# One-hot matrices of the second and third message-passing layers moved from the Vector engine to the Scalar engine

A Trainium2 kernel in raw Bass, reviewed for correctness before it was run.

## The reference

~~~python
import numpy as np
import jax
import jax.numpy as jnp
def _softmax(x, axis=-1):
    return jax.nn.softmax(x, axis=axis)
def _gelu(x):
    return jax.nn.gelu(x, approximate=True)
def _silu(x):
    return jax.nn.silu(x)
def _sigmoid(x):
    return jax.nn.sigmoid(x)
def _layernorm(x, axis=-1, eps=1e-05):
    m = jnp.mean(x, axis=axis, keepdims=True)
    v = jnp.var(x, axis=axis, keepdims=True)
    return (x - m) / jnp.sqrt(v + eps)
def _scatter_add(tgt, idx, src, axis=0):
    return tgt.at[idx].add(src)
def _segment_sum(src, seg, n):
    return jax.ops.segment_sum(src, seg, n)
kernel_name = 'mk_gnn_preln_d4_gnn_r16_d17c29'
def setup_inputs(seed: int=0):
    np.random.seed(seed)
    _w = jnp.asarray
    def _rec_inputs():
        import jax
        import jax.numpy as jnp
        _gk = jax.random.key(seed)
        x = -0.0003713 + 1 * jax.random.normal(jax.random.fold_in(_gk, 1), (6250, 256), jnp.float32)
        _s = jax.random.randint(jax.random.fold_in(_gk, 2), (50000,), 0, 6250, jnp.int32)
        _d = jax.random.randint(jax.random.fold_in(_gk, 3), (50000,), 0, 6250, jnp.int32)
        _loop = jnp.arange(6250, dtype=jnp.int32)
        src = jnp.concatenate([_s, _d, _loop])
        dst = jnp.concatenate([_d, _s, _loop])
        _o = jnp.argsort(dst, stable=True)
        src = src[_o]
        dst = dst[_o]
        edge_type_8 = jax.random.randint(jax.random.fold_in(_gk, 13), (106250,), 0, 8, jnp.int32)
        return (x, src, dst, edge_type_8)
    x, src, dst, edge_type_8 = _rec_inputs()
    def _L0_gnn_setup():
        import jax, jax.numpy as jnp
        import numpy as np
        N_NODES = 3125
        N_EDGES = 50000
        DIM = 256
        HEADS = 8
        DIM_OUT = 32
        key = jax.random.key(seed)
        ks = jax.random.split(key, 9)
        s = 1.0 / np.sqrt(DIM)
        inner = HEADS * DIM_OUT
        return {'x': jax.random.normal(ks[0], (N_NODES, DIM), dtype=jnp.float32), 'Wq': jax.random.uniform(ks[1], (DIM, inner), jnp.float32, -s, s), 'bq': jax.random.uniform(ks[2], (inner,), jnp.float32, -s, s), 'Wk': jax.random.uniform(ks[3], (DIM, inner), jnp.float32, -s, s), 'bk': jax.random.uniform(ks[4], (inner,), jnp.float32, -s, s), 'Wv': jax.random.uniform(ks[5], (DIM, inner), jnp.float32, -s, s), 'bv': jax.random.uniform(ks[6], (inner,), jnp.float32, -s, s), 'src': jax.random.randint(ks[7], (N_EDGES,), 0, N_NODES), 'dst': jax.random.randint(ks[8], (N_EDGES,), 0, N_NODES)}
    _L0_gnn_all = _L0_gnn_setup()
    _L0_gnn_in = {k: v for k, v in _L0_gnn_all.items() if k in ('Wq', 'bq', 'Wk', 'bk', 'Wv', 'bv')}
    del _L0_gnn_all
    def _L1_gnn_setup():
        import jax, jax.numpy as jnp
        import numpy as np
        N = 3125
        DIM = 256
        E = 50000
        def _srgnn_conv(x, W, b, src, dst, num_nodes):
            xl = x @ W.T + b
            msgs = xl[src]
            agg = jax.ops.segment_sum(msgs, dst, num_segments=num_nodes)
            cnt = jax.ops.segment_sum(jnp.ones((src.shape[0],), x.dtype), dst, num_segments=num_nodes)
            return agg / jnp.maximum(cnt, 1.0)[:, None]
        key = jax.random.key(seed)
        ks = jax.random.split(key, 11)
        stdv = 1.0 / np.sqrt(DIM)
        u = lambda k, shape: jax.random.uniform(k, shape, jnp.float32, -stdv, stdv)
        hidden = jax.random.normal(ks[0], (N, DIM), jnp.float32)
        edge_index = jax.random.randint(ks[1], (2, E), 0, N, jnp.int64)
        return {'hidden': hidden, 'edge_index': edge_index, 'W_in': u(ks[2], (DIM, DIM)), 'b_in': u(ks[3], (DIM,)), 'W_out': u(ks[4], (DIM, DIM)), 'b_out': u(ks[5], (DIM,)), 'W_ih': u(ks[6], (3 * DIM, 2 * DIM)), 'b_ih': u(ks[7], (3 * DIM,)), 'W_hh': u(ks[8], (3 * DIM, DIM)), 'b_hh': u(ks[9], (3 * DIM,))}
    _L1_gnn_all = _L1_gnn_setup()
    _L1_gnn_in = {k: v for k, v in _L1_gnn_all.items() if k in ('W_in', 'b_in', 'W_out', 'b_out', 'W_ih', 'b_ih', 'W_hh', 'b_hh')}
    del _L1_gnn_all
    def _L2_gnn_setup():
        import jax, jax.numpy as jnp
        import numpy as np
        N = 3125
        E = 50000
        DIN = 256
        DOUT = 256
        R = 8
        key = jax.random.key(seed)
        k1, k2, k3, k4, k5, k6 = jax.random.split(key, 6)
        h = jax.random.normal(k1, (N, DIN), dtype=jnp.float32)
        weight = jax.random.normal(k2, (R, DIN, DOUT), dtype=jnp.float32) * (1.0 / np.sqrt(DIN))
        sl_w = jax.random.normal(k3, (DOUT, DIN), dtype=jnp.float32) * (1.0 / np.sqrt(DIN))
        sl_b = jax.random.normal(k4, (DOUT,), dtype=jnp.float32) * 0.01
        edge_index = jax.random.randint(k5, (2, E), 0, N, dtype=jnp.int32)
        edge_type = jax.random.randint(k6, (E,), 0, R, dtype=jnp.int32)
        return {'h': h, 'weight': weight, 'sl_w': sl_w, 'sl_b': sl_b, 'edge_index': edge_index, 'edge_type': edge_type, 'num_nodes': N}
    _L2_gnn_all = _L2_gnn_setup()
    _L2_gnn_in = {k: v for k, v in _L2_gnn_all.items() if k in ('weight', 'sl_w', 'sl_b')}
    del _L2_gnn_all
    def _L3_gnn_setup():
        import jax, jax.numpy as jnp
        import numpy as np
        N_NODES = 6250
        N_EDGES = 100000
        D_IN = 256
        HEADS = 8
        D_HEAD = 32
        NEG_SLOPE = 0.2
        BN_EPS = 1e-05
        key = jax.random.key(seed)
        ks = jax.random.split(key, 8)
        x = jax.random.normal(ks[0], (N_NODES, D_IN), dtype=jnp.float32)
        edge_index = jax.random.randint(ks[1], (2, N_EDGES), 0, N_NODES, dtype=jnp.int32)
        W = jax.random.normal(ks[2], (D_IN, HEADS * D_HEAD), dtype=jnp.float32) / np.sqrt(D_IN)
        att_src = jax.random.normal(ks[3], (HEADS, D_HEAD), dtype=jnp.float32) / np.sqrt(D_HEAD)
        att_dst = jax.random.normal(ks[4], (HEADS, D_HEAD), dtype=jnp.float32) / np.sqrt(D_HEAD)
        bias = jax.random.normal(ks[5], (HEADS * D_HEAD,), dtype=jnp.float32) * 0.01
        gamma = jnp.ones((HEADS * D_HEAD,), dtype=jnp.float32)
        beta = jnp.zeros((HEADS * D_HEAD,), dtype=jnp.float32)
        return {'x': x, 'edge_index': edge_index, 'W': W, 'att_src': att_src, 'att_dst': att_dst, 'bias': bias, 'gamma': gamma, 'beta': beta}
    _L3_gnn_all = _L3_gnn_setup()
    _L3_gnn_in = {k: v for k, v in _L3_gnn_all.items() if k in ('W', 'att_src', 'att_dst', 'bias', 'gamma', 'beta')}
    del _L3_gnn_all
    return {'x': x, 'src': src, 'dst': dst, 'edge_type_8': edge_type_8, 'L0_gnn_Wq': _L0_gnn_in['Wq'], 'L0_gnn_bq': _L0_gnn_in['bq'], 'L0_gnn_Wk': _L0_gnn_in['Wk'], 'L0_gnn_bk': _L0_gnn_in['bk'], 'L0_gnn_Wv': _L0_gnn_in['Wv'], 'L0_gnn_bv': _L0_gnn_in['bv'], 'L1_gnn_W_in': _L1_gnn_in['W_in'], 'L1_gnn_b_in': _L1_gnn_in['b_in'], 'L1_gnn_W_out': _L1_gnn_in['W_out'], 'L1_gnn_b_out': _L1_gnn_in['b_out'], 'L1_gnn_W_ih': _L1_gnn_in['W_ih'], 'L1_gnn_b_ih': _L1_gnn_in['b_ih'], 'L1_gnn_W_hh': _L1_gnn_in['W_hh'], 'L1_gnn_b_hh': _L1_gnn_in['b_hh'], 'L2_gnn_weight': _L2_gnn_in['weight'], 'L2_gnn_sl_w': _L2_gnn_in['sl_w'], 'L2_gnn_sl_b': _L2_gnn_in['sl_b'], 'L3_gnn_W': _L3_gnn_in['W'], 'L3_gnn_att_src': _L3_gnn_in['att_src'], 'L3_gnn_att_dst': _L3_gnn_in['att_dst'], 'L3_gnn_bias': _L3_gnn_in['bias'], 'L3_gnn_gamma': _L3_gnn_in['gamma'], 'L3_gnn_beta': _L3_gnn_in['beta']}
def reference(x, src, dst, edge_type_8, L0_gnn_Wq, L0_gnn_bq, L0_gnn_Wk, L0_gnn_bk, L0_gnn_Wv, L0_gnn_bv, L1_gnn_W_in, L1_gnn_b_in, L1_gnn_W_out, L1_gnn_b_out, L1_gnn_W_ih, L1_gnn_b_ih, L1_gnn_W_hh, L1_gnn_b_hh, L2_gnn_weight, L2_gnn_sl_w, L2_gnn_sl_b, L3_gnn_W, L3_gnn_att_src, L3_gnn_att_dst, L3_gnn_bias, L3_gnn_gamma, L3_gnn_beta):
    import jax
    import jax.numpy as jnp
    def _L0_gnn_ref(x, Wq, bq, Wk, bk, Wv, bv, src, dst):
        import jax, jax.numpy as jnp
        import numpy as np
        N_NODES = 3125
        N_EDGES = 50000
        DIM = 256
        HEADS = 8
        DIM_OUT = 32
        n = x.shape[0]
        q = (x @ Wq + bq).reshape(n, HEADS, DIM_OUT)
        k = (x @ Wk + bk).reshape(n, HEADS, DIM_OUT)
        v = (x @ Wv + bv).reshape(n, HEADS, DIM_OUT)
        scores = jnp.einsum('ehd,ehd->eh', q[src], k[dst]) / jnp.sqrt(jnp.asarray(DIM_OUT, dtype=x.dtype))
        m = jax.ops.segment_max(scores, dst, num_segments=n)
        m = jnp.where(jnp.isfinite(m), m, 0.0)
        e = jnp.exp(scores - m[dst])
        z = jax.ops.segment_sum(e, dst, num_segments=n)
        p = e / jnp.maximum(z[dst], 1e-16)
        out = jax.ops.segment_sum(v[src] * p[:, :, None], dst, num_segments=n)
        return out.reshape(n, HEADS * DIM_OUT)
    def _L1_gnn_ref(hidden, edge_index, W_in, b_in, W_out, b_out, W_ih, b_ih, W_hh, b_hh):
        import jax, jax.numpy as jnp
        import numpy as np
        N = 3125
        DIM = 256
        E = 50000
        def _srgnn_conv(x, W, b, src, dst, num_nodes):
            xl = x @ W.T + b
            msgs = xl[src]
            agg = jax.ops.segment_sum(msgs, dst, num_segments=num_nodes)
            cnt = jax.ops.segment_sum(jnp.ones((src.shape[0],), x.dtype), dst, num_segments=num_nodes)
            return agg / jnp.maximum(cnt, 1.0)[:, None]
        src, dst = (edge_index[0], edge_index[1])
        n = hidden.shape[0]
        input_in = _srgnn_conv(hidden, W_in, b_in, src, dst, n)
        input_out = _srgnn_conv(hidden, W_out, b_out, dst, src, n)
        inputs = jnp.concatenate([input_in, input_out], axis=-1)
        gi = inputs @ W_ih.T + b_ih
        gh = hidden @ W_hh.T + b_hh
        i_r, i_i, i_n = jnp.split(gi, 3, axis=-1)
        h_r, h_i, h_n = jnp.split(gh, 3, axis=-1)
        reset_gate = jax.nn.sigmoid(i_r + h_r)
        input_gate = jax.nn.sigmoid(i_i + h_i)
        new_gate = jnp.tanh(i_n + reset_gate * h_n)
        return (1.0 - input_gate) * hidden + input_gate * new_gate
    def _L2_gnn_ref(h, weight, sl_w, sl_b, edge_index, edge_type, num_nodes):
        import jax, jax.numpy as jnp
        import numpy as np
        N = 3125
        E = 50000
        DIN = 256
        DOUT = 256
        R = 8
        src, dst = (edge_index[0], edge_index[1])
        hW = jnp.einsum('nd,rde->rne', h, weight)
        msg = hW[edge_type, src]
        m = jax.ops.segment_sum(msg, dst, num_segments=num_nodes)
        deg = jax.ops.segment_sum(jnp.ones_like(dst, dtype=h.dtype), dst, num_segments=num_nodes)
        deg = jnp.maximum(deg, 1.0)[:, None]
        return h @ sl_w.T + sl_b + m / deg
    def _L3_gnn_ref(x, edge_index, W, att_src, att_dst, bias, gamma, beta):
        import jax, jax.numpy as jnp
        import numpy as np
        N_NODES = 6250
        N_EDGES = 100000
        D_IN = 256
        HEADS = 8
        D_HEAD = 32
        NEG_SLOPE = 0.2
        BN_EPS = 1e-05
        N = x.shape[0]
        H, D = att_src.shape
        xh = (x @ W).reshape(N, H, D)
        a_src = jnp.einsum('nhd,hd->nh', xh, att_src)
        a_dst = jnp.einsum('nhd,hd->nh', xh, att_dst)
        loops = jnp.arange(N, dtype=edge_index.dtype)
        src = jnp.concatenate([edge_index[0], loops])
        dst = jnp.concatenate([edge_index[1], loops])
        e = jax.nn.leaky_relu(a_src[src] + a_dst[dst], NEG_SLOPE)
        m = jax.ops.segment_max(e, dst, num_segments=N)
        e = jnp.exp(e - m[dst])
        denom = jax.ops.segment_sum(e, dst, num_segments=N)
        alpha = e / denom[dst]
        msg = xh[src] * alpha[:, :, None]
        out = jax.ops.segment_sum(msg, dst, num_segments=N).reshape(N, H * D) + bias
        mean = jnp.mean(out, axis=0)
        var = jnp.var(out, axis=0)
        out = (out - mean) * jax.lax.rsqrt(var + BN_EPS) * gamma + beta
        return out + x
    edge_index = jnp.stack([src, dst])
    h = jnp.maximum(_layernorm(x, axis=-1), 0.0)
    x = x + _L0_gnn_ref(h, L0_gnn_Wq, L0_gnn_bq, L0_gnn_Wk, L0_gnn_bk, L0_gnn_Wv, L0_gnn_bv, src, dst)
    h = jnp.maximum(_layernorm(x, axis=-1), 0.0)
    x = x + _L1_gnn_ref(h, edge_index, L1_gnn_W_in, L1_gnn_b_in, L1_gnn_W_out, L1_gnn_b_out, L1_gnn_W_ih, L1_gnn_b_ih, L1_gnn_W_hh, L1_gnn_b_hh)
    h = jnp.maximum(_layernorm(x, axis=-1), 0.0)
    x = x + _L2_gnn_ref(h, L2_gnn_weight, L2_gnn_sl_w, L2_gnn_sl_b, edge_index, edge_type_8, 6250)
    h = jnp.maximum(_layernorm(x, axis=-1), 0.0)
    x = x + _L3_gnn_ref(h, edge_index, L3_gnn_W, L3_gnn_att_src, L3_gnn_att_dst, L3_gnn_bias, L3_gnn_gamma, L3_gnn_beta)
    return x
_drawn_inputs = setup_inputs
def setup_inputs(seed=0):
    import zlib
    import numpy as np
    out = dict(_drawn_inputs(seed))
    spreads = {'L3_gnn_gamma': (1.0, 0.2), 'L3_gnn_beta': (0.0, 0.1)}
    factors = {'L0_gnn_Wq': 4.43,
     'L0_gnn_bq': 8.0,
     'L0_gnn_Wk': 4.563,
     'L0_gnn_bk': 8.0,
     'L1_gnn_b_in': 8.0,
     'L1_gnn_b_out': 7.361,
     'L1_gnn_b_ih': 4.593,
     'L1_gnn_b_hh': 6.729,
     'L2_gnn_sl_b': 8.0,
     'L3_gnn_bias': 8.0}
    for name, (base, spread) in spreads.items():
        noise = np.random.default_rng([zlib.crc32(name.encode()), seed]).standard_normal(out[name].shape)
        drawn = base * np.exp(spread * noise) if base else spread * noise
        out[name] = jnp.asarray(drawn.astype(out[name].dtype))
    for name, factor in factors.items():
        out[name] = (out[name] * factor).astype(out[name].dtype)
    return out
~~~

## The kernel before

This version passed the check below.

Parts that the change does not touch are left out, as marked.

~~~python
from contextlib import ExitStack
import numpy as np
import concourse.bass as bass
from concourse import mybir
F32, I32, U8, BF16 = mybir.dt.float32, mybir.dt.int32, mybir.dt.uint8, mybir.dt.bfloat16
ALU, ACT, AX = mybir.AluOpType, mybir.ActivationFunctionType, mybir.AxisListType
DVE = mybir.EngineType.DVE
PE = mybir.EngineType.PE
P = 128
N, D, HEADS, DH, RELS, EDGES = 6250, 256, 8, 32, 8, 106250
TILES = 50
NP = TILES * P
COLS = 16 * -(-EDGES // (16 * P))
SLOTS = 880
GROUP = 8
RING = 16
HELD = 3 * GROUP
ITERS = SLOTS // RING
ACCW = D + HEADS
KHW = D + 1
SUMW = ACCW + HEADS
ROW = 2 * D + HEADS
BIG = 2.0 ** 126
HW = DH + 1
MIDS = 4 * D
ACC_AT = 16512
KH_AT = ACC_AT + 4 * TILES * SUMW
# ... lines 28 to 53 left out
def build(nc, ctx, a, out):
    def sb(name, shape, dt=F32):
        return ctx.enter_context(nc.sbuf_tensor(name, shape, dt))
    def sem(name):
        return ctx.enter_context(nc.semaphore(name))
    def dram(name, shape, dt=F32):
        return nc.dram_tensor(name, shape, dt).ap()
# ... lines 61 to 84 left out
    ADST_AT, ADSTW = KH_AT + 4 * adst_at, 3 * HEADS
# ... lines 86 to 106 left out
    psum = ctx.enter_context(nc.psum_tensor("psum", [P, 8, 512], F32))
# ... lines 108 to 121 left out
    KEYS, EROWS = 1024, P * COLS // 1024
    FIRST_K, LAST_K = 10, 17
    TILE_BIT, NODE_BIT = 24, 16
    MASKS = 4
    PROWS = P - EROWS
    PBLK = KEYS // P
    GROUPS = SLOTS // GROUP
    SORTED = (sum(range(1, FIRST_K + 1)) + sum(range(FIRST_K + 1, LAST_K + 1)) + LAST_K - FIRST_K) % 2
# ... lines 130 to 167 left out
    PHASES = LAST_K - FIRST_K
# ... lines 169 to 172 left out
    CONSTS = 10
# ... lines 174 to 194 left out
    BATCH, XBATCHES = 5, 4
    AHEAD = 14
    IN_MASKS, IN_MERGES = (24, 28, 32, 36, 40, 44), 26
# ... lines 198 to 233 left out
    def dense_scalar(act):
# ... lines 235 to 252 left out
        def normal(t):
# ... lines 254 to 257 left out
            s.activation(d_nb[t % 3], x_of(t), ACT.Identity, bias=d_shift[:, t:t + 1],
                         scale=d_rsd[:, t:t + 1]).then_inc(norm_ready, 1)
        def hidden(t):
            act.wait_ge(turn_ps, t + 1)
            if t >= 2:
                act.wait_ge(proj_ps, t - 1)
            s.activation(d_ht[t % 2], psum[:, 6, 0:D], ACT.Relu).then_inc(ht_ready, 1)
        def keep(t):
            act.wait_ge(qv_ps, t + 1)
            if t >= 3:
                act.wait_ge(qv_stored[t % 3], 16 * (t // 3))
            s.mul(d_qv[t % 3][:, 0:D], psum[:, 4 + t % 2, 0:D], scale_q)
            s.copy(heads_of(d_qv[t % 3][:, D:]), by_head(psum[:, 4 + t % 2, D:2 * D])).then_inc(b_ready, 1)
            act.wait_ge(proj_ps, t + 1)
            s.copy(kh3[:, t:t + 1, 0:D].rearrange("p a f -> p (a f)"), psum[:, 7, 0:D]).then_inc(key_sb, 1)
        for q in range(3):
            s.copy(ends_of(d_qv[q][:, D:]), ones[:, 0:HEADS])
# ... lines 275 to 292 left out
    def dense_tensor(pe):
# ... lines 294 to 309 left out
        for t in range(TILES):
# ... lines 311 to 320 left out
            yield t
    def tiles_behind(m, half):
        return 3 if half else int(m >= 2)
    def const_sync(sp):
        for to, name in ((first.u_dst, "dst"), (first.u_src, "src"), (first.u_typ, "typ")):
            sp.dma_start(to, a[name].rearrange("p c -> (p c)").rearrange("(r k) -> r k", k=KEYS)).then_inc(loaded, 16)
        sp.dma_start(bias_rest, a["b0"].to_broadcast([3, W0])).then_inc(loaded, 16)
        sp.dma_start(w0_rows.rearrange("p (k n) -> p k n", k=2), kmajor(a["w0"], 2)).then_inc(weights_sem, 16)
        for t in range(TILES):
# ... lines 330 to 336 left out
    def const_gpsimd(pool):
# ... lines 338 to 342 left out
        imprecise = dict(allow_small_or_imprecise_dtypes=True)
        g.iota(iota_row[:, :], [[1, P]], base=0, channel_multiplier=0, **imprecise).then_inc(consts, 1)
        g.iota(part_f, [[1, 1]], base=0, channel_multiplier=1, **imprecise).then_inc(consts, 1)
        g.iota(tile1_pad, [[1, PBLK]], base=1, channel_multiplier=PBLK, **imprecise).then_inc(consts, 1)
# ... lines 347 to 362 left out
    def split_bias(pool):
# ... lines 364 to 376 left out
        pool.wait_ge(bias_split, 10)
    def blocks(ap, d):
        return ap.rearrange("p (n w d) -> p n w d", w=2, d=d)
    def merge(c, to, of, d, flip=False, hi=None):
# ... lines 381 to 384 left out
        c.then(v.tensor_tensor(to_hi, hi, lo[:, :, ::-1] if flip else lo, ALU.max))
    def ps_cols(half):
        return psum[:, 2 * half:2 * half + 2, :].rearrange("p b c -> p (b c)")
    INVERSE_AT = (10, 22, 36, 50)
    def const_vector(dve):
# ... lines 390 to 394 left out
        for t in range(TILES - 1):
            if t >= MASKS:
                dve.wait_ge(mask_used, t - MASKS + 1)
            v.tensor_scalar(first.mask[t % MASKS], first.tile1_b, float(t + 1), None, ALU.is_equal).then_inc(mask_ready, 1)
            if t in (18, 30):
                dense_inverse(dve, c, (18, 30).index(t))
# ... lines 401 to 441 left out
        for k in range(FIRST_K + 1, LAST_K + 1):
# ... lines 443 to 446 left out
            if m == 4:
                dense_inverse(dve, c, 9)
            dve.wait_ge(upper_kept, n + 1)
            merge(c, first.keys[1 - at], ps_cols(0), 1 << m, hi=first.upper(0, 1 << m))
            at = 1 - at
# ... lines 452 to 455 left out
            if m in (1, 2):
                dense_inverse(dve, c, 6 + m)
            dve.wait_ge(upper_kept, n + 2)
            merge(c, first.keys[1 - at], ps_cols(1), KEYS // 2, hi=first.upper(1, KEYS // 2))
            at = 1 - at
# ... lines 461 to 464 left out
    def const_scalar(act):
# ... lines 466 to 469 left out
        for m in range(PHASES):
            for half, d in enumerate((1 << m, KEYS // 2)):
# ... lines 472 to 474 left out
                elif m:
                    for _ in range(tiles_behind(m - 1, 1)):
                        next(dense)
                act.wait_ge(cols_turned, 2 * m + half + 1)
                nc.scalar.copy(first.upper(half, d), blocks(ps_cols(half), d)[:, :, 1]).then_inc(upper_kept, 1)
        for _ in dense:
            pass
    def const_tensor(pe):
# ... lines 483 to 501 left out
        for m in range(PHASES):
            for half, stages in enumerate((1, m + 1)):
                at = (at + stages) % 2
                pe.wait_ge(cols_ready, 2 * m + half + 1)
                for b in range(PBLK):
                    mm = t.transpose(ps_cols(half)[:, b * P:(b + 1) * P], first.keys[at][:, b * P:(b + 1) * P], ident[:, :])
                mm.then_inc(cols_turned, 1)
                for _ in range(2 * tiles_behind(m, half)):
                    next(dense, None)
# ... lines 511 to 598 left out
    TI = TILES // 2
# ... lines 600 to 618 left out
    def normalise(dve, c, i, p, x):
        dve.wait_ge(std_ready, now(i, p))
        c.then(nc.vector.reciprocal(rsd[p], sd[p]))
        nc.vector.tensor_scalar(nb[p], x[p], mv[p][:, 0:1], rsd[p], ALU.subtract,
                                ALU.mult).then_inc(norm_ready, 1)
    def turn(pe, i, p):
        pe.wait_ge(norm_ready, now(i, p))
        for k in range(2):
            mm = nc.tensor.transpose(psum[:, p, k * P:(k + 1) * P], nb[p][:, k * P:(k + 1) * P], ident[:, :])
        mm.then_inc(turn_ps, 1)
    def turned_relu(act, ip, p):
        act.wait_ge(turn_ps, now(ip, p))
        nc.scalar.activation(ht[p], psum[:, p, 0:D], ACT.Relu).then_inc(ht_ready, 1)
    def project(to, p, w, width, at, size):
        for k in range(2):
# ... lines 634 to 642 left out
    def gather(pool, j, b, table, width, index):
        pool.wait_ge(agg_done, prev(j, b, RING))
        nc.gpsimd.indirect_dma_start(rows[:, b, 0:width], None, table,
                                     bass.IndirectOffsetOnAxis(index, 0)).then_inc(ring[b], 16)
    more_ring = [sem(f"more_ring{b}") for b in range(HELD - RING)]
    AT_ONCE = 4
    def row_landed(m):
        use, b = divmod(m, HELD)
        return (ring[b], landed(ITERS + use)) if b < RING else (more_ring[b - RING], 16 * (use + 1))
    def held_rows(width):
        return flat[:, 0:HELD * width].rearrange("p (r w) -> p r w", w=width)
    def gather_ahead(pool, m, to, table, index):
        if m >= HELD and m % AT_ONCE == 0:
            pool.wait_ge(agg_done, RING + SLOTS + m - HELD + AT_ONCE)
        nc.gpsimd.indirect_dma_start(to, None, table,
                                     bass.IndirectOffsetOnAxis(index, 0)).then_inc(row_landed(m)[0], 16)
    def slot_tiles(engine, s0, count=RING, of=tile_i):
        _, tiles = nc.values_load_multi_w_load_instructions(
            of[0:1, bass.ds(s0, count)], engines=[engine], min_val=0, max_val=TILES - 1,
            skip_runtime_bounds_check_because="a minimum with TILES - 1 made them")
        return tiles
    def slot_places(engine, s0, count, of, start, each):
        _, places = nc.values_load_multi_w_load_instructions(
            of[0:1, bass.ds(s0, count)], engines=[engine], min_val=start, max_val=start + 4 * (TILES - 1) * each,
            skip_runtime_bounds_check_because="a minimum with TILES - 1 made the tiles that they are made of")
        return [p.with_bounds(min_val=start, max_val=start + 4 * (TILES - 1) * each, guaranteed_mod_val=start % 4,
                              out_of_modulus=4) - start for p in places]
    def acc_places(s0, count):
        return slot_places(DVE, s0, count, acc_at_i, ACC_AT, SUMW)
    def at_place(table, place, width):
        return table[:, :].bitcast(U8)[:, bass.ds(place, 4 * width)].bitcast(F32)
    def one_hots(dve, j, s0, h, to=oh, local=dl):
        if to is oh:
            dve.wait_ge(agg_done, prev(j, h * GROUP + GROUP - 1, RING))
        nc.vector.tensor_tensor(
            to[:, h], iota_row[:, :].unsqueeze(1).to_broadcast([P, GROUP, P]),
            local[:, bass.ds(s0 + h * GROUP, GROUP)].unsqueeze(2).to_broadcast([P, GROUP, P]),
            ALU.is_equal).then_inc(oh_ready, 1)
    def aggregate(pe, j, b, row, banks=(6, 7)):
        pe.wait_ge(acc_done, now(j, b - len(banks), RING))
        nc.tensor.matmul(psum[:, banks[b % len(banks)], 0:row.shape[1]], oh[:, b // GROUP, b % GROUP], row,
                         start=True, stop=True).then_inc(agg_done, 1)
    def accumulate(dve, j, b, place, width, banks=(6, 7), sums=acc):
        dve.wait_ge(agg_done, now(j, b, RING))
        dve.wait_ge(acc_done, now(j, b - 1, RING))
        to = at_place(sums, place, width)
        nc.vector.tensor_tensor(to, to, psum[:, banks[b % len(banks)], 0:width], ALU.add).then_inc(acc_done, 1)
    def slot_bank(n, plan):
        banks, each, width = plan
        per_bank = 512 // width
        place = n % (len(banks) * per_bank)
        return psum[:, banks[place // per_bank], place % per_bank * width:(place % per_bank + 1) * width]
    def aggregate_run(pe, n, base, row, plan):
        banks, each, width = plan
        held = len(banks) * (512 // width)
        if n % each == 0:
            pe.wait_ge(acc_done, RING + base + n - held + each)
        mm = nc.tensor.matmul(slot_bank(n, plan), oh[:, n % RING // GROUP, n % GROUP], row, start=True, stop=True)
        if n % each == each - 1:
            mm.then_inc(agg_done, each)
    def accumulate_run(dve, n, base, place, plan, sums=acc):
        banks, each, width = plan
        dve.wait_ge(agg_done, RING + base + n // each * each + each)
        dve.wait_ge(acc_done, RING + base + n)
        to = at_place(sums, place, width)
# ... lines 708 to 717 left out
    GH = GROUP * HEADS
# ... lines 719 to 722 left out
    def dot_attention():
# ... lines 724 to 732 left out
        LINK = 2 * GROUP
# ... lines 734 to 765 left out
        CLEARED = 20 * SUMW
        def on_gpsimd(pool):
            for j in range(ITERS):
                for b in range(RING):
                    s = j * RING + b
                    if s == GROUP:
                        nc.gpsimd.memset(acc[:, CLEARED:], 0.0).then_inc(sums_clear, 1)
                    gather(pool, j, b, qv_tab, ROW, src_i[:, s:s + 1])
        def on_sync(sp):
            for j, h in groups:
# ... lines 776 to 779 left out
                sp.dma_start(far16[h], node_rows[g * GROUP:(g + 1) * GROUP, :].unsqueeze(0)
                             .to_broadcast([P, GROUP, P])).then_inc(group_in[h], 16)
                if j > 0:
                    sp.wait_ge(across_ready, nth(j - 1, h))
                for k, of in enumerate((breaks_on, breaks_back)):
                    sp.dma_start(breaks16[h][k * GH:(k + 1) * GH, 0:P], of[g * GROUP:(g + 1) * GROUP, :].unsqueeze(0)
                                 .to_broadcast([HEADS, GROUP, P])).then_inc(group_in[h], 16)
        def turn_hot(pe, j, h):
            pe.wait_ge(far_ready, nth(j, h))
# ... lines 789 to 831 left out
        def sums_of(pe, j, h, slots):
            pe.wait_ge(wide_ready, nth(j, h))
            for s in slots:
# ... lines 835 to 838 left out
                nc.tensor.matmul(psum[:, banks[b % len(banks)], 0:ACCW], hot[(nth(j, h) - 1) % 3][:, s],
                                 rows[:, b, vat:vat + ACCW], start=True, stop=True).then_inc(agg_done, 1)
        def on_tensor(pe):
            pe.wait_ge(begun, 1)
# ... lines 843 to 887 left out
        def far_of(act, j, h):
            act.wait_ge(group_in[h], 48 * (j + 1))
            nc.scalar.activation(far16[h], far16[h], ACT.Square, bias=minus_part).then_inc(far_ready, 1)
        def near(act, j, h):
            act.wait_ge(far_ready, nth(j, h))
            act.wait_ge(key_ps, prev(j, 4 * h + 3, 8))
            nc.scalar.activation(oht[:, h], far16[h], ACT.Relu, scale=-1.0, bias=1.0).then_inc(oht_sb, 1)
        def keep_turned(act, j, h):
            n = nth(j, h) - 1
            act.wait_ge(oht_ps, now(j, h))
            if n >= 3:
                act.wait_ge(agg_done, RING + GROUP * (n - 2))
            nc.scalar.activation(hot[n % 3].rearrange("p g e -> p (g e)"), ps_turn, ACT.Relu, scale=-1.0,
                                 bias=1.0).then_inc(wide_ready, 1)
        def links_of(act, j, h):
            if j > 0:
# ... lines 904 to 909 left out
        def inherit(act, j, h):
            act.wait_ge(mark_ready, now(j, h))
            act.wait_ge(bound_ready, nth(j, h) - 1)
            nc.scalar.activation(inherited[h], by_link(bound[1 - h])[:, :, LINK - 1], ACT.Identity,
                                 bias=first_link[h], scale=-1.0).then_inc(inherit_ready, 1)
        def lower_factor(act, j, h):
            act.wait_ge(fall_ps, nth(j, h))
            nc.scalar.activation(alpha[h], ps_fall, ACT.Exp, scale=-1.0).then_inc(alpha_ready, 1)
        def weights_of(act, j, h):
            act.wait_ge(diff_ps, nth(j, h))
# ... lines 920 to 1059 left out
    def edge_attention():
        half_in, break_in, node_in = more_ring[0:6], (att_in, loaded), group_in
        IN_GATHERS, IN_DOT, IN_BREAKS = 16 * (3 * SLOTS // HELD), 48 * ITERS, (16, 64)
        SPAN = 2 * GROUP
        spans, groups = range(SLOTS // SPAN), range(SLOTS // GROUP)
        RINGS = 3
        PLACES = RINGS * SPAN
        banks = (1, 5, 6, 7)
        before, slots_before = len(groups), 4 * SLOTS
        SH = SPAN * HEADS
# ... lines 1070 to 1075 left out
        LINK = 2 * SPAN
# ... lines 1077 to 1093 left out
        PARTS = 4
# ... lines 1095 to 1449 left out
    def l0e_sync(sp):
        def load(t):
            i, p = at_tile(t, 1)
            if t >= 2:
                sp.wait_ge(a_ready, prev(i, p))
            sp.dma_start(xb[p], tile_rows(a["x"], t)).then_inc(x_in[p], 16)
        def store_hidden(t):
# ... lines 1457 to 1577 left out
    def l0e_scalar(act):
        def fold():
            for w in range(2):
                act.wait_ge(fold_turned, w + 1)
                nc.scalar.copy(raw_w[w], psum[:, w, :]).then_inc(fold_kept, 1)
                yield
            for w in range(2):
# ... lines 1585 to 1589 left out
            for w in range(2):
                for k in range(2):
                    for n, (at, size) in enumerate(((0, 2 * D), (2 * D, D))):
                        act.wait_ge(fold_ps, 4 * w + 2 * k + n + 1)
                        nc.scalar.copy(folded[:, 2 * w + k, at:at + size], psum[:, 6 + n, 0:size]).then_inc(fold_sb, 1)
                        yield
        folding = fold()
        root(act, *at_tile(0, 1))
        for t in range(TILES):
# ... lines 1599 to 1601 left out
            act.wait_ge(norm_ready, now(i, p))
            nc.scalar.activation(kh3[:, t:t + 1, 0:D].rearrange("p a f -> p (a f)"), nb[p], ACT.Relu).then_inc(b_ready, 1)
            if t >= 20:
                next(folding, None)
# ... lines 1606 to 1612 left out
    def sort_by_source(dve, c):
# ... lines 1614 to 1622 left out
        for t in range(TILES - 1):
            if t >= MASKS:
                dve.wait_ge(mask_used, TILES - 1 + t - MASKS + 1)
            v.tensor_scalar(second.mask[t % MASKS], second.tile1_b, float(t + 1), None, ALU.is_equal).then_inc(mask_ready, 1)
            yield "count", t
        c.step(v.tensor_scalar(second.tile1_i, second.tile1_i, TILE_BIT, None, ALU.logical_shift_left))
# ... lines 1629 to 1663 left out
        for m in range(PHASES):
# ... lines 1665 to 1668 left out
            for _ in range(3):
                yield None
            dve.wait_ge(upper_kept, n + 1)
            merge(c, second.keys[1 - at], ps_cols(0), 1 << m, hi=second.upper(0, 1 << m))
            at = 1 - at
# ... lines 1674 to 1679 left out
            for _ in range(3):
                yield None
            dve.wait_ge(upper_kept, n + 2)
            merge(c, second.keys[1 - at], ps_cols(1), KEYS // 2, hi=second.upper(1, KEYS // 2))
            at = 1 - at
# ... lines 1685 to 1721 left out
    EACH = SLOTS // TILES
# ... lines 1723 to 1727 left out
    def l1_sync(sp):
        for to, name in ((second.u_src, "src"), (second.u_dst, "dst")):
            sp.dma_start(to, a[name].rearrange("p c -> (p c)").rearrange("(r k) -> r k", k=KEYS)).then_inc(ends_in, 16)
        sp.wait_ge(pads_ready, 2)
        sp.dma_start(second.keys_i[0][EROWS:P, :], second.pads.rearrange("r b j -> r (b j)")).then_inc(pads_in, 16)
        sp.wait_ge(pads_in, 32)
        def load(t):
            if t > 0:
                sp.wait_ge(half_ps, t)
            sp.dma_start(g_h, tile_rows(h1_tab, t)).then_inc(h_in[t % 2], 16)
        sp.wait_ge(by_source, 1)
        load(0)
        for t in range(TILES):
# ... lines 1741 to 1749 left out
    def l1_gpsimd(pool):
        pool.wait_ge(ones_set, 1)
        for n in range(2 * SLOTS):
            s = n % SLOTS
            if n == SLOTS:
                pool.wait_ge(by_source, 1)
            index = src_i if n < SLOTS else out_src_i
            gather_ahead(pool, n, l1_rows[:, n % HELD, 0:D], h1_tab, index[:, s:s + 1])
    EDGE_PLAN, REL_PLAN = ((4, 5, 6, 7), 2, KHW), (range(8), 4, D)
    def l1_vector(dve):
        v, c = nc.vector, v_own.bind(dve)
        def halve(t, phase):
            if t >= TILES:
                return
            p, total = t % 2, acc3[:, t:t + 1, 0:KHW].rearrange("p a f -> p (a f)")
            if phase == 0:
                if t >= 2:
                    dve.wait_ge(half_ps, t - 1)
                c.step(v.tensor_scalar_min(marks6[:, p, 3:6], total[:, D:].to_broadcast([P, 3]), 1.0))
                c.step(v.tensor_scalar_max(g_max[:, p:p + 1], total[:, D:], 1.0))
            if phase == 1:
                c.wait()
                c.step(v.reciprocal(rdeg[:, t:t + 1], g_max[:, p:p + 1]))
            if phase == 2:
                c.wait()
                v.tensor_scalar(total[:, 0:D], total[:, 0:D], rdeg[:, t:t + 1], None, ALU.mult).then_inc(half_ready, 1)
        v.memset(l1_rows[:, :, D:KHW], 1.0).then_inc(ones_set, 1)
        c.step(v.memset(marks6, 1.0))
        one_hots(dve, K1, 0, 0)
        one_hots(dve, K1, 0, 1)
        c.then(v.memset(acc[:, :], 0.0))
        sorting = sort_by_source(dve, c)
        for n in range(2 * SLOTS):
            j, b, s = K1 + n // RING, n % RING, n % SLOTS
            if b == 0:
                places = acc_places(s, RING) if n < SLOTS else slot_places(DVE, s, RING, out_at_i, KH_AT, KHW)
            accumulate_run(dve, n, SLOTS, places[b], EDGE_PLAN, acc if n < SLOTS else kh)
            after = n + GROUP
            if n % GROUP == 2 and n > GROUP and after < 2 * SLOTS:
                one_hots(dve, K1 + after // RING, after % SLOTS // RING * RING, after % RING // GROUP,
                         local=dl if after < SLOTS else out_dl)
            if n % 3 == 1 and n < SLOTS:
                due[n] = next(sorting, None)
            if n >= SLOTS:
                halve(*divmod(n - SLOTS, EACH))
        assert next(sorting, "end") == "end"
        dve.wait_ge(acc_done, now(K1 + 2 * ITERS - 1, RING - 1, RING))
    def l1_scalar(act):
        for m in range(PHASES):
            for half, d in enumerate((1 << m, KEYS // 2)):
                act.wait_ge(cols_turned, 2 * PHASES + 2 * m + half + 1)
                nc.scalar.copy(second.upper(half, d), blocks(ps_cols(half), d)[:, :, 1]).then_inc(upper_kept, 1)
        for k in range(TILES):
            p = k % 2
            act.wait_ge(half_ps, k + 1)
            nc.scalar.copy(g_turned[p], psum[:, 0, :].rearrange("p (c f) -> p c f", f=D))
            nc.scalar.copy(marks_row[p], psum[0:6, 1, 0:P]).then_inc(half_sb, 1)
            act.wait_ge(part_ps, k + 1)
            if k >= 2:
                act.wait_ge(part_out[p], 16 * (k // 2))
            nc.scalar.copy(g_part[p][:, 0:2], psum[:, 2, :].rearrange("p (c f) -> p c f", f=D))
            nc.scalar.copy(g_part[p][:, 2:4], psum[:, 3, :].rearrange("p (c f) -> p c f", f=D)).then_inc(part_sb, 1)
    def l1_tensor(pe):
        t = nc.tensor
        def gates_of(k, phase):
            p = k % 2
            turned = [g_turned[p][:, b // 2, b % 2 * P:(b % 2 + 1) * P] for b in range(4)]
            weight = [folded[:, 0], folded[:, 1], w_hh[:, 0], w_hh[:, 1]]
            if phase == 4:
                pe.wait_ge(half_ready, k + 1)
                pe.wait_ge(h_in[p], 16 * (k // 2 + 1))
                pe.wait_ge(half_sb, k)
                for b in range(2):
                    t.transpose(psum[:, 0, b * P:(b + 1) * P], acc3[:, k, b * P:(b + 1) * P], ident[:, :])
            elif phase == 5:
                for b in range(2):
                    t.transpose(psum[:, 0, D + b * P:D + (b + 1) * P], g_h[:, b * P:(b + 1) * P], ident[:, :])
                t.matmul(psum[0:6, 1, 0:P], marks6[:, p], ident[:, :], start=True, stop=True).then_inc(half_ps, 1)
            elif 8 <= phase < 12:
                if phase == 8:
                    pe.wait_ge(half_sb, k + 1)
                    pe.wait_ge(part_sb, k)
                b = phase - 8
                t.matmul(psum[:, 2, :], turned[b], weight[b][:, 0:2 * D], start=b == 0, stop=False)
            elif phase == 12:
                t.matmul(psum[:, 2, :], marks_row[p], gb_in[:, 0:2 * D], start=False, stop=True)
                t.matmul(psum[:, 3, 0:D], turned[0], weight[0][:, 2 * D:], start=True, stop=False)
# ... lines 1837 to 1848 left out
            for b in range(PBLK):
                mm = t.matmul(psum[:, 0, n:n + 1], second.mask[n % MASKS][:, b * P:(b + 1) * P], one_b[0:EROWS],
                              start=b == 0, stop=b == PBLK - 1)
            mm.then_inc(mask_used, 1)
        def count_pads():
            pe.wait_ge(cnt_ready, 2)
            by_row = tcount.rearrange("p (r b) -> p r b", b=PBLK)
            for b in range(PBLK):
                mm = t.matmul(psum[0:PROWS, 0, 64 + b:64 + b + 1], by_row[:, :, b], ones[:, 0:1], start=True, stop=True)
            mm.then_inc(pads_ps, 1)
        def turn_keys(n, at):
            pe.wait_ge(cols_ready, 2 * PHASES + n + 1)
            for b in range(PBLK):
                mm = t.transpose(ps_cols(n % 2)[:, b * P:(b + 1) * P], second.keys[at][:, b * P:(b + 1) * P], ident[:, :])
            mm.then_inc(cols_turned, 1)
        def turn_slots():
            pe.wait_ge(cols_ready, 4 * PHASES + 1)
            for s in range(GROUP):
                mm = t.transpose(psum[:, s // 4, (s % 4) * P:(s % 4 + 1) * P], second.sorted_f[:, s * P:(s + 1) * P], ident[:, :])
            mm.then_inc(slots_turned, 1)
        pe.wait_ge(ones_set, 1)
        for n in range(2 * SLOTS):
            j, b = K1 + n // RING, n % RING
            if n % GROUP == 0:
                pe.wait_ge(oh_ready, 2 * (j - K1) + b // GROUP + 1)
            pe.wait_ge(*row_landed(n))
            aggregate_run(pe, n, SLOTS, l1_rows[:, n % HELD, 0:KHW], EDGE_PLAN)
            if n >= SLOTS and (n - SLOTS) // EACH < TILES:
                gates_of(*divmod(n - SLOTS, EACH))
            what, at = due.get(n - 1) or (None, None)
            if what == "count":
                count(at)
            if what == "pads":
                count_pads()
            if what == "turn":
                turn_keys(*at)
            if what == "slots":
                turn_slots()
    stage_of(sync=l1_sync, gpsimd=l1_gpsimd, vector=l1_vector, scalar=l1_scalar, tensor=l1_tensor)
    place[0] = common_end
    gx = xb
    gh, gpart, gout, gturned, gpre, gnew, gcand = (carve(n) for n in (D, 4 * D, D, D, 2 * D, D, D))
    cmax, cinv, marks3 = (carve(n) for n in (1, 1, 3))
    marks3_row = [m[0:3] for m in marks_row]
    CHUNKS = [(0, 512), (512, 512), (1024, 512), (1536, 512), (2048, 256)]
    ON_ACT = 3
    g_in, old_in = ([sem(f"{n}{p}") for p in range(2)] for n in ("g_in", "old_in"))
    pre_ready, base_ready, gt_ps, gt_sb, gate_ps = (
        sem(n) for n in ("pre_ready", "base_ready", "gt_ps", "gt_sb", "gate_ps"))
# ... lines 1898 to 1902 left out
    def mix_sync(sp):
        def load(t):
# ... lines 1905 to 1910 left out
            if t >= 2:
                sp.wait_ge(xs_ready, t - 1)
                sp.wait_ge(norm_ready, prev(i, p))
            sp.dma_start(gx[p], tile_rows(x1_tab, t)).then_inc(x_in[p], 16)
        load(0)
# ... lines 1916 to 1991 left out
    def mix_scalar(act):
        s = nc.scalar
        def turned(t):
# ... lines 1995 to 1998 left out
            s.copy(gturned[p], ps_out)
            s.copy(marks3_row[p], ps_marks).then_inc(gt_sb, 1)
        def gate(t):
            p = t % 2
# ... lines 2003 to 2011 left out
        for t in range(TILES):
            i, p = at_tile(t)
            act.wait_ge(turn_ps, now(i - TI, p))
            s.activation(ht[p], ps_norm, ACT.Relu).then_inc(ht_ready, 1)
            if t + 1 < TILES:
                gate(t + 1)
            act.wait_ge(out_a[p], 16 * (i - TI + 1))
            for k, (at, size) in enumerate(CHUNKS[:ON_ACT]):
                if k == 2 and t + 1 < TILES:
                    root(act, *at_tile(t + 1))
                act.wait_ge(chunk_ps, 5 * t + k + 1)
                s.copy(hwb[p][:, at:at + size], psum[:, 3 + k, :]).then_inc(chunk_act, 1)
    def mix_tensor(pe):
        t_ = nc.tensor
# ... lines 2026 to 2069 left out
                    if k < ON_ACT:
                        pe.wait_ge(chunk_act, ON_ACT * (t - 1) + k + 1)
                    elif k == ON_ACT:
                        pe.wait_ge(a_ready, now(*at_tile(t - 1)))
                    else:
                        pe.wait_ge(b_ready, now(*at_tile(t - 1)))
                project(psum[:, 3 + k, 0:size], p, w2_rows, W2, at, size).then_inc(chunk_ps, 1)
    stage_of(sync=mix_sync, gpsimd=mix_gpsimd, vector=mix_vector, scalar=mix_scalar, tensor=mix_tensor)
    K2 = 3 * ITERS
    l2_rows = held_rows(SUMW)
    W3 = D + 2 * HEADS
    w3_rows = wts[:, 0:2 * W3]
    w3_wide = w3_rows.rearrange("p (k n) -> p k n", k=2)
    att_both = bcast[:, 0:2 * D].rearrange("p (a f) -> p a f", a=2)
    folding = [wts[:, 2 * W3 + k * 2 * D:2 * W3 + (k + 1) * 2 * D].rearrange("p (a f) -> p a f", a=2) for k in range(2)]
    def l2_sync(sp):
        load_weights(sp, (w3_wide[:, :, 0:D], kmajor(a["w3"], 2)))
        sp.dma_start(bcast, a["rows3"].to_broadcast([P, 5 * D])).then_inc(att_in, 16)
    def l2_gpsimd(pool):
        for n in range(SLOTS):
            m = 2 * SLOTS + n
            gather_ahead(pool, m, l2_rows[:, m % HELD, 0:D], hw_tab, rel_i[:, n:n + 1])
    def l2_vector(dve):
        c = v_own.bind(dve)
        one_hots(dve, K2, 0, 0)
        one_hots(dve, K2, 0, 1)
        c.then(nc.vector.memset(acc[:, :], 0.0))
        def fold_scores(k):
            w = w3_wide[:, k, 0:D].unsqueeze(1).to_broadcast([P, 2, D])
            c.then(nc.vector.tensor_tensor(folding[k], w, att_both, ALU.mult))
            c.step(nc.vector.tensor_reduce(w3_wide[:, k, D:].rearrange("p (a h) -> p a h", a=2),
                                           folding[k].rearrange("p a (h d) -> p a h d", d=DH), axis=AX.X, op=ALU.add))
        for n in range(SLOTS):
            j, b = K2 + n // RING, n % RING
            if b == 0:
                places = acc_places(n, RING)
            accumulate_run(dve, n, 3 * SLOTS, places[b], REL_PLAN)
            if n == 2 * RING + 4:
                dve.wait_ge(att_in, 16)
                dve.wait_ge(weights_sem, 16 + 32 + 16)
                fold_scores(0)
            if n == 2 * RING + 12:
                fold_scores(1)
            after = n + GROUP
            if n % GROUP == 2 and n > GROUP and after < SLOTS:
                one_hots(dve, K2 + after // RING, after // RING * RING, after % RING // GROUP)
        dve.wait_ge(acc_done, now(K2 + ITERS - 1, RING - 1, RING))
    def l2_tensor(pe):
        for n in range(SLOTS):
            j, b = K2 + n // RING, n % RING
            if n % GROUP == 0:
                pe.wait_ge(oh_ready, 2 * (j - K1) + b // GROUP + 1)
            m = 2 * SLOTS + n
            pe.wait_ge(*row_landed(m))
            aggregate_run(pe, n, 3 * SLOTS, l2_rows[:, m % HELD, 0:D], REL_PLAN)
    stage_of(sync=l2_sync, gpsimd=l2_gpsimd, vector=l2_vector, tensor=l2_tensor)
    place[0] = common_end
    xs4, x3b, xr = ([row for _ in range(2) for row in carve(n)] for n in (D, D, ACCW))
    xs_in, x3_out, xh_out = (*x_in, *h_in), (*out_b, *part_out), (*out_a, *rows_out[4:6])
    x_used = sem("x_used")
    def xs_landed(t):
        return 16 * ((3 * TI + 1 if t % 4 < 2 else TI) + t // 4 + 1)
    def x3_stored(t):
        return 16 * ((2 * TI + 1 if t % 4 < 2 else TI) + t // 4 + 1)
    def xh_stored(t):
        return 16 * ((2 * TI + 1 if t % 4 < 2 else 0) + t // 4 + 1)
    pairs = kh[:, 3072:3072 + TILES * 2 * HEADS].rearrange("p (t a h) -> p t a h", a=2, h=HEADS)
    def l3_sync(sp):
        def load(t):
            if t >= 4:
                sp.wait_ge(x_used, t - 3)
            sp.dma_start(xs4[t % 4], tile_rows(xs_tab, t)).then_inc(xs_in[t % 4], 16)
        def store_rows(t):
            sp.wait_ge(act_evac, now(t // 2, t % 2))
            sp.dma_start(tile_rows(xh_tab, t), xr[t % 4]).then_inc(xh_out[t % 4], 16)
        for t in range(3):
            load(t)
        for t in range(TILES):
            if t + 3 < TILES:
                load(t + 3)
# ... lines 2150 to 2212 left out
    def l3_tensor(pe):
        pe.wait_ge(weights_sem, 16 + 32 + 16)
        turn(pe, *at_tile(0, 3))
        for t in range(TILES):
# ... lines 2217 to 2219 left out
            pe.wait_ge(ht_ready, now(i - TI, p))
            pe.wait_ge(act_evac, prev(t // 2, p))
            project(psum[:, 2 + p, 0:W3], p, w3_rows, W3, 0, W3).then_inc(proj_ps, 1)
    stage_of(sync=l3_sync, vector=l3_vector, scalar=l3_scalar, tensor=l3_tensor)
    edge_attention()
    bias_b, gamma_b, beta_b = bcast[:, 2 * D:3 * D], bcast[:, 3 * D:4 * D], bcast[:, 4 * D:5 * D]
    FULL, REST = N // P, N % P
    NT, FXH, FX, SQ = FULL + 1, 4, 4, 4
# ... lines 2228 to 2256 left out
    def final_vector(dve):
# ... lines 2258 to 2281 left out
        LEAD = 4
# ... lines 2283 to 2310 left out
        c.then(v.tensor_tensor(lift_b, beta_b, mean_b, ALU.subtract))
        def scale(t):
            row = fx[t % FX][0:count_of(t)]
            c.step(v.tensor_tensor(total_of(t), total_of(t), by_head(gain_b[0:count_of(t)]), ALU.mult))
# ... lines 2315 to 2324 left out
    def final_tensor(pe):
# ... lines 2326 to 2328 left out
        for t in range(NT):
# ... lines 2330 to 2335 left out
            mm = t_.matmul(psum[:, 1, 0:D], ones[0:n, :], sq[t % SQ][0:n], start=t == 0, stop=t == FULL)
            mm.then_inc(var_ps if t == FULL else sq_used, 1)
    def final_scalar(act):
        act.wait_ge(es_ready, 1)
        nc.scalar.activation(by_edges, by_edges, ACT.Exp).then_inc(wself_ready, 1)
        nc.scalar.activation(by_own, by_own, ACT.Exp).then_inc(wself_ready, 1)
        for t in range(NT):
            act.wait_ge(row_ready, t + 1)
            if t >= SQ:
                act.wait_ge(sq_used, t - SQ + 1)
            nc.scalar.activation(by_head(sq[t % SQ][0:count_of(t)]), total_of(t), ACT.Square).then_inc(sq_ready, 1)
        act.wait_ge(var_sb, 1)
        nc.scalar.activation(gain_b, shift_b, ACT.Sqrt).then_inc(gain_ready, 1)
# ... lines 2349 to 2415 left out
UPTO = None
def kernel(**inputs):
# ... lines 2418 to 2440 left out
    args = {k[3:]: nc.dram_tensor(k, v.shape, mybir.dt.from_np(v.dtype), kind="ExternalInput").ap()
            for k, v in arrays.items()}
    out = nc.dram_tensor("out", (N, D), F32, kind="ExternalOutput").ap()
# ... lines 2444 to 2447 left out
~~~

## The change

The change takes the building of the 128x128 one-hot matrices in stages l1 and l2 off VectorE, which also does the accumulation and the second sort. ScalarE now builds each group of eight: eight `Square` activations of `local - iota`, then one in-place `Relu` of `1 - square`, which is 1 where the index matches and 0 elsewhere. `l1_scalar` becomes a single walk over the slots that interleaves this with its old work of keeping the sort's upper halves and evacuating the gate matmuls. `l2` gains a scalar program, and the `oh_ready` waits are renumbered by global group.

~~~diff
--- before.py
+++ after.py
@@ -670,15 +670,17 @@
     def acc_places(s0, count):
         return slot_places(DVE, s0, count, acc_at_i, ACC_AT, SUMW)
     def at_place(table, place, width):
         return table[:, :].bitcast(U8)[:, bass.ds(place, 4 * width)].bitcast(F32)
-    def one_hots(dve, j, s0, h, to=oh, local=dl):
-        if to is oh:
-            dve.wait_ge(agg_done, prev(j, h * GROUP + GROUP - 1, RING))
-        nc.vector.tensor_tensor(
-            to[:, h], iota_row[:, :].unsqueeze(1).to_broadcast([P, GROUP, P]),
-            local[:, bass.ds(s0 + h * GROUP, GROUP)].unsqueeze(2).to_broadcast([P, GROUP, P]),
-            ALU.is_equal).then_inc(oh_ready, 1)
+    squares_ready = sem("squares_ready")
+    def one_hots(act, g, s0, local):
+        of = oh[:, g % 2]
+        act.wait_ge(agg_done, RING + SLOTS + GROUP * (g - 1))
+        for s in range(GROUP):
+            sq = nc.scalar.activation(of[:, s], iota_row[:, :], ACT.Square, scale=-1.0, bias=local[:, s0 + s:s0 + s + 1])
+        sq.then_inc(squares_ready, 1)
+        act.wait_ge(squares_ready, g + 1)
+        nc.scalar.activation(of, of, ACT.Relu, scale=-1.0, bias=1.0).then_inc(oh_ready, 1)
     def aggregate(pe, j, b, row, banks=(6, 7)):
         pe.wait_ge(acc_done, now(j, b - len(banks), RING))
         nc.tensor.matmul(psum[:, banks[b % len(banks)], 0:row.shape[1]], oh[:, b // GROUP, b % GROUP], row,
                          start=True, stop=True).then_inc(agg_done, 1)
@@ -1774,42 +1776,58 @@
                 c.wait()
                 v.tensor_scalar(total[:, 0:D], total[:, 0:D], rdeg[:, t:t + 1], None, ALU.mult).then_inc(half_ready, 1)
         v.memset(l1_rows[:, :, D:KHW], 1.0).then_inc(ones_set, 1)
         c.step(v.memset(marks6, 1.0))
-        one_hots(dve, K1, 0, 0)
-        one_hots(dve, K1, 0, 1)
         c.then(v.memset(acc[:, :], 0.0))
         sorting = sort_by_source(dve, c)
         for n in range(2 * SLOTS):
             j, b, s = K1 + n // RING, n % RING, n % SLOTS
             if b == 0:
                 places = acc_places(s, RING) if n < SLOTS else slot_places(DVE, s, RING, out_at_i, KH_AT, KHW)
             accumulate_run(dve, n, SLOTS, places[b], EDGE_PLAN, acc if n < SLOTS else kh)
-            after = n + GROUP
-            if n % GROUP == 2 and n > GROUP and after < 2 * SLOTS:
-                one_hots(dve, K1 + after // RING, after % SLOTS // RING * RING, after % RING // GROUP,
-                         local=dl if after < SLOTS else out_dl)
             if n % 3 == 1 and n < SLOTS:
                 due[n] = next(sorting, None)
             if n >= SLOTS:
                 halve(*divmod(n - SLOTS, EACH))
         assert next(sorting, "end") == "end"
         dve.wait_ge(acc_done, now(K1 + 2 * ITERS - 1, RING - 1, RING))
     def l1_scalar(act):
-        for m in range(PHASES):
-            for half, d in enumerate((1 << m, KEYS // 2)):
-                act.wait_ge(cols_turned, 2 * PHASES + 2 * m + half + 1)
-                nc.scalar.copy(second.upper(half, d), blocks(ps_cols(half), d)[:, :, 1]).then_inc(upper_kept, 1)
-        for k in range(TILES):
+        def hots(g):
+            if g == GROUPS:
+                act.wait_ge(by_source, 1)
+            one_hots(act, g, g % GROUPS * GROUP, dl if g < GROUPS else out_dl)
+        def keep_upper(k):
+            m, half = divmod(k, 2)
+            act.wait_ge(cols_turned, 2 * PHASES + k + 1)
+            d = KEYS // 2 if half else 1 << m
+            nc.scalar.copy(second.upper(half, d), blocks(ps_cols(half), d)[:, :, 1]).then_inc(upper_kept, 1)
+        def keep_turned(k):
             p = k % 2
             act.wait_ge(half_ps, k + 1)
             nc.scalar.copy(g_turned[p], psum[:, 0, :].rearrange("p (c f) -> p c f", f=D))
             nc.scalar.copy(marks_row[p], psum[0:6, 1, 0:P]).then_inc(half_sb, 1)
+        def keep_part(k):
+            p = k % 2
             act.wait_ge(part_ps, k + 1)
             if k >= 2:
                 act.wait_ge(part_out[p], 16 * (k // 2))
             nc.scalar.copy(g_part[p][:, 0:2], psum[:, 2, :].rearrange("p (c f) -> p c f", f=D))
             nc.scalar.copy(g_part[p][:, 2:4], psum[:, 3, :].rearrange("p (c f) -> p c f", f=D)).then_inc(part_sb, 1)
+        act.wait_ge(ones_set, 1)
+        hots(0)
+        hots(1)
+        for n in range(2 * SLOTS):
+            if n % GROUP == 1 and n > GROUP and n // GROUP + 1 < 2 * GROUPS:
+                hots(n // GROUP + 1)
+            what, at = due.get(n - 1) or (None, None)
+            if what == "turn":
+                keep_upper(at[0])
+            k, phase = divmod(n - SLOTS, EACH)
+            if n >= SLOTS and k < TILES:
+                if phase == 6:
+                    keep_turned(k)
+                if phase == 15:
+                    keep_part(k)
     def l1_tensor(pe):
         t = nc.tensor
         def gates_of(k, phase):
             p = k % 2
@@ -1869,9 +1887,9 @@
         pe.wait_ge(ones_set, 1)
         for n in range(2 * SLOTS):
             j, b = K1 + n // RING, n % RING
             if n % GROUP == 0:
-                pe.wait_ge(oh_ready, 2 * (j - K1) + b // GROUP + 1)
+                pe.wait_ge(oh_ready, n // GROUP + 1)
             pe.wait_ge(*row_landed(n))
             aggregate_run(pe, n, SLOTS, l1_rows[:, n % HELD, 0:KHW], EDGE_PLAN)
             if n >= SLOTS and (n - SLOTS) // EACH < TILES:
                 gates_of(*divmod(n - SLOTS, EACH))
@@ -2090,10 +2108,8 @@
             m = 2 * SLOTS + n
             gather_ahead(pool, m, l2_rows[:, m % HELD, 0:D], hw_tab, rel_i[:, n:n + 1])
     def l2_vector(dve):
         c = v_own.bind(dve)
-        one_hots(dve, K2, 0, 0)
-        one_hots(dve, K2, 0, 1)
         c.then(nc.vector.memset(acc[:, :], 0.0))
         def fold_scores(k):
             w = w3_wide[:, k, 0:D].unsqueeze(1).to_broadcast([P, 2, D])
             c.then(nc.vector.tensor_tensor(folding[k], w, att_both, ALU.mult))
@@ -2109,21 +2125,20 @@
                 dve.wait_ge(weights_sem, 16 + 32 + 16)
                 fold_scores(0)
             if n == 2 * RING + 12:
                 fold_scores(1)
-            after = n + GROUP
-            if n % GROUP == 2 and n > GROUP and after < SLOTS:
-                one_hots(dve, K2 + after // RING, after // RING * RING, after % RING // GROUP)
         dve.wait_ge(acc_done, now(K2 + ITERS - 1, RING - 1, RING))
+    def l2_scalar(act):
+        for g in range(GROUPS):
+            one_hots(act, 2 * GROUPS + g, g * GROUP, dl)
     def l2_tensor(pe):
         for n in range(SLOTS):
-            j, b = K2 + n // RING, n % RING
             if n % GROUP == 0:
-                pe.wait_ge(oh_ready, 2 * (j - K1) + b // GROUP + 1)
+                pe.wait_ge(oh_ready, 2 * GROUPS + n // GROUP + 1)
             m = 2 * SLOTS + n
             pe.wait_ge(*row_landed(m))
             aggregate_run(pe, n, 3 * SLOTS, l2_rows[:, m % HELD, 0:D], REL_PLAN)
-    stage_of(sync=l2_sync, gpsimd=l2_gpsimd, vector=l2_vector, tensor=l2_tensor)
+    stage_of(sync=l2_sync, gpsimd=l2_gpsimd, vector=l2_vector, scalar=l2_scalar, tensor=l2_tensor)
     place[0] = common_end
     xs4, x3b, xr = ([row for _ in range(2) for row in carve(n)] for n in (D, D, ACCW))
     xs_in, x3_out, xh_out = (*x_in, *h_in), (*out_b, *part_out), (*out_a, *rows_out[4:6])
     x_used = sem("x_used")
~~~

## The check

The check is the build for the chip, then a run in the instruction-level simulator with its race detector on. The run must end, and the outputs must be finite and agree with the reference within bounds. The ways it can end:

A. it passes
B. a data race: two accesses to the same memory (SBUF, PSUM or DRAM) that nothing orders, a PSUM bank conflict among them
C. a semaphore race: a wait that different increments can meet, or an increment or clear that is not ordered with a wait and can change what the wait sees
D. deadlock or hang: instructions wait on each other for ever, whether the build finds the cycle, the simulator stops, or the run times out
E. NaN or inf turns up in an output or on the way
F. wrong values: finite, but they differ from the reference by more than the check allows
G. a read of memory that was never written or still holds another tile's data, or an access out of bounds
H. the build refuses the kernel: no space, an operand or instruction that the hardware rules do not allow, or a check of the builder such as low-precision accumulation
I. the chip stops the program with an error

## The review, before the run

**One-hot buffer `oh`, reuse.** ScalarE writes `oh[:, g % 2]` and PE reads `oh[:, n % RING // GROUP, ...]`. Since SLOTS = 880 = 55·16, the parity agrees in all three passes.
- Group g may overwrite group g-2 once slots up to 8(g-1)-1 are aggregated. The wait is `RING + SLOTS + GROUP * (g - 1)`, and `accumulate_run` counts slot n as RING + SLOTS + n + 1, so this is exact.
- g = 0 waits for 888 and g = 1 for 896, both reached by the end of the first attention.
- In l2, g starts at 220. The wait is RING + 880 + 1760 + 8(g'-1), where g' is the group within l2. That equals RING + 3·SLOTS + 8(g'-1), which matches base `3 * SLOTS`.
- `agg_done` rises by 2 or 4 at a time, and both divide 8.

**Counts of `oh_ready`.** l1 calls `hots(0)`, `hots(1)`, then one at n = 9, 17, ..., 1745, giving groups 2 to 219. That is 220 increments. l2 adds 110 and waits for `2 * GROUPS + n // GROUP + 1`. The old formula gave 4·ITERS = 220 as the same offset.

**`Square` to `Relu`.** Only the last of eight squares increments `squares_ready`, and the wait is g + 1. ScalarE finishes in order, and `keep` already covers two writes with one increment. No other engine increments this semaphore.

**Trace order of `due`.** `l1_scalar` now reads `due`, which `l1_vector` fills. `l1_tensor` already depended on vector being traced first; `l1_scalar` now needs the same.

**Deadlock, first half.** At ScalarE position n, all groups through n//8 exist, and group n//8 + 1 exists too unless n is a multiple of 8.
- `keep_upper` follows PE's `turn_keys` at slot n, which needs no later group.
- VectorE wants `upper_kept` only after three more yields, so at least nine slots later.
- The `by_source` wait stands at n = 873, before group 110. Groups up to 109 (slots to 879) are built by n = 865, so VectorE can reach every sort step (the last is at n = 877 at the latest).
- A `turn` due at 874 or later would hang, but three idle yields, the merge, the row stages and the slot turn follow the last one.
- The old code read `out_dl` on VectorE at n = 874, so the sort was already through by then.

**Deadlock, second half.** EACH = 17. `keep_turned` at phase 6 follows `half_ps` from phase 5. PE needs `half_sb` at phase 8. `keep_part` sits at phase 15, and even if `part_ps` rises at phase 16, PE already has that slot's group. The order `keep_turned(k)`, `keep_part(k)`, `keep_turned(k+1)` is unchanged, so the guards on `g_turned`, `marks_row` and `g_part` remain.

**`out_dl` across engines.** This place deserves the least trust. VectorE used to write and read it; now ScalarE reads it behind `by_source`. The increment is in lines not shown. GpSimd waits on it for `out_src_i`, and sync waits on it before `load(0)`, which suggests it ends the sort. If it fired before `out_dl` was written, that would be a race.

**Numerics.** Integer indices give squares of 0 or at least 1, so the result is exactly 1 or 0. Padding indices outside 0..127 give 0. `far_of` and `near` already use this pair of functions on what appear to be the same local indices. `dl` and `out_dl` appear to be float tables; their declarations are hidden.

**Build.** No new SBUF tensor moves the fixed `ACC_AT`. One semaphore is added. The Trainium skill's overview gives 256 per core, and this kernel reuses some with offsets, so the budget may be tight, but new ones are still allocated freely in later stages. A hidden caller with the old `one_hots` signature would break the build. None is likely, because `oh_ready` starts l1 at zero and the edge attention reuses other counters.

**PSUM.** `one_hots` touches none, and the bank users and their waits are as before.

A 77%, B 7%, C 1%, D 5%, E 1%, F 2%, G 1%, H 5%, I 1%

Forecast: A

## The result

The version passed the check. It also gave the right result on a Trainium2 chip.

## Why

Four places carried the risk, and printed lines close most of each.

**Reuse of the two halves of `oh`.** ScalarE writes `oh[:, g % 2]` and PE reads it in `aggregate_run`. What orders an overwrite is `act.wait_ge(agg_done, RING + SLOTS + GROUP * (g - 1))`. After an odd slot n of l1 (`each` is 2 there) the counter stands at RING + SLOTS + n + 1, as `accumulate_run` shows. So group g starts once slots 0 to 8(g-1)-1 are aggregated, which covers the half's last reader, group g-2. In l2, g starts at 220, and 880 + 8·220 = 2640 = 3·SLOTS, the base that l2's `aggregate_run` uses. With `g - 2` in place of `g - 1`, the Squares could write a half that matmuls are still reading.

**The two steps inside a group.** The Relu works in place on eight earlier Squares. `act.wait_ge(squares_ready, g + 1)` stands between them, and only the last Square of a group increments that semaphore. Groups run 0 to 219 in l1 and 220 to 329 in l2 with no gap, so g + 1 is always the right count. Restarting g at 0 in l2 would have made this wait pass at once and the `agg_done` wait too low.

**The waits for `oh_ready`.** l1 raises it 220 times: groups 0 and 1, then one group at each n = 9, 17, ..., 1745. PE waits for `n // GROUP + 1`, and in l2 for `2 * GROUPS + n // GROUP + 1`. The first equals the old formula; the second does too, since K2 = 3·ITERS lies 2·ITERS = 110 trips after K1, which l1's base of SLOTS puts at ITERS (its own line is not printed).

**ScalarE's program order.** PE's slots now depend on ScalarE, and ScalarE's copies depend on PE, so their interleaving decides whether the stage ends.
- In PE's code, slot 0's `oh_ready` wait comes before the first `turn_keys`. Had `l1_scalar` kept its old loop of `cols_turned` waits ahead of `hots(0)`, PE would have waited for the Relu behind that loop, and ScalarE for a transpose behind slot 0.
- In the new walk, position n has already built group n//8, and also n//8 + 1, where l1 has such a group, unless n is a multiple of 8. `keep_upper` waits for a transpose that PE issues after slot n, so no later group is needed.
- The `by_source` wait is at n = 873, before group 110. Group 109 was built at n = 865, so slots to 879 can run and VectorE can take its last sort step, at n = 877 at the latest.
- In the second half `keep_turned` stands at phase 6. PE raises `half_ps` at phase 5 and wants `half_sb` at phase 8. The order of copies per tile is the old one, so the guards on `g_turned`, `marks_row` and `g_part` still hold.

**Numbers.** `Square` with scale -1 and bias `local` gives the squared index difference: 0 on a match and at least 1 elsewhere. Relu of one minus that gives 1 or 0. The version before already used the same pair in `far_of` and `near`, and it passed.

**`out_dl`.** The old VectorE code read its first eight columns at n = 874, before that trip's `next(sorting, None)`, and passed. Those columns, which group 110 needs, were therefore written by the step at n = 871 at the latest.

The evidence does not show the line that raises `by_source`, nor the trip of the last `turn`. That both are placed well rests on the pass and the chip run. None of the slips named here was run.

## On a chip

The simulator need not show how the activation table rounds `Square`. The Trainium skill's ScalarE page gives `square` a generation budget of 1 ULP, so a difference of 1 could leave a tiny nonzero weight where an exact 0 is meant. The chip run gave the right result, so any such error was within the bounds; its size is not shown.

## The review in hindsight

The forecast of A was right. The deciding step was the position-by-position walk of ScalarE: "At ScalarE position n, all groups through n//8 exist, and group n//8 + 1 exists too unless n is a multiple of 8." Together with the count for `by_source` at n = 873, it closed, as far as the printed lines go, the main way for this change to hang, a cycle between ScalarE and PE. The `agg_done` arithmetic for l2 (880 + 1760 = 2640) closed the reuse question in the same way.

One argument was left half used. The review noted that "The old code read `out_dl` on VectorE at n = 874", but used it only against a hang. The same line bounds when the first eight columns of `out_dl` are written, so the doubt about a race shrinks to where `by_source` is raised relative to that write.

The numerics paragraph says "so the result is exactly 1 or 0". On the chip that needs an exact `Square` at differences of 0 and ±1; the table's ULP budget was not weighed.

## What to carry to other kernels

When work moves to an engine that already waits on its consumer, walk the new program position by position and check that each wait, followed through the other engines, needs nothing that this engine issues later. Recompute every shared counter across all passes with its offset, because a group index that runs on through two stages works only if each wait is written for the global count. An in-place second step on the same engine should stand behind a wait that covers the first step, or an explicit drain, as the wait on `squares_ready` does here.
